# State-norm clamp computed on all 128 partitions, with the reciprocal written straight to PSUM in place of a spreading matmul

A Trainium2 kernel in raw Bass, reviewed for correctness before it was run.

## The reference

~~~python
import numpy as np
import jax
import jax.numpy as jnp
def _softmax(x, axis=-1):
    return jax.nn.softmax(x, axis=axis)
def _gelu(x):
    return jax.nn.gelu(x, approximate=True)
def _silu(x):
    return jax.nn.silu(x)
def _sigmoid(x):
    return jax.nn.sigmoid(x)
def _layernorm(x, axis=-1, eps=1e-05):
    m = jnp.mean(x, axis=axis, keepdims=True)
    v = jnp.var(x, axis=axis, keepdims=True)
    return (x - m) / jnp.sqrt(v + eps)
def _scatter_add(tgt, idx, src, axis=0):
    return tgt.at[idx].add(src)
def _segment_sum(src, seg, n):
    return jax.ops.segment_sum(src, seg, n)
kernel_name = 'mk_seq_preln_d1_jaxref_r8_3629d3'
def setup_inputs(seed: int=0):
    np.random.seed(seed)
    _w = jnp.asarray
    def _L0_attn_setup():
        import jax, jax.numpy as jnp
        import numpy as np
        D_MODEL = 128
        D_STATE = 16
        D_CONV = 4
        EXPAND = 2
        D_INNER = D_MODEL * EXPAND
        def soft_clamp(x, lo, hi, sharp):
            c = (hi + lo) / 2.0
            r = (hi - lo) / 2.0
            return jnp.tanh((x - c) / (r + 1e-08) * sharp) / sharp * r + c
        key = jax.random.key(seed)
        ks = jax.random.split(key, 9)
        B, L = (2, 128)
        x = jax.random.normal(ks[0], (B, L, D_MODEL), jnp.float32)
        norm_w = jnp.ones((D_MODEL,), jnp.float32)
        W_in = jax.random.normal(ks[1], (2 * D_INNER, D_MODEL), jnp.float32) * 0.02
        conv_w = jax.random.normal(ks[2], (D_INNER, 1, D_CONV), jnp.float32) * 0.02
        conv_b = jnp.zeros((D_INNER,), jnp.float32)
        W_dt = jax.random.normal(ks[3], (D_INNER, D_INNER), jnp.float32) * 0.02
        b_dt = jnp.full((D_INNER,), -2.0, jnp.float32)
        W_B = jax.random.normal(ks[4], (D_STATE, D_INNER), jnp.float32) * 0.02
        W_C = jax.random.normal(ks[5], (D_STATE, D_INNER), jnp.float32) * 0.02
        A_log = jax.random.normal(ks[6], (D_INNER, D_STATE), jnp.float32) * 0.1
        D_param = jnp.full((D_INNER,), 0.1, jnp.float32)
        W_out = jax.random.normal(ks[7], (D_MODEL, D_INNER), jnp.float32) * 0.02
        residual_scale = jnp.asarray(0.3, jnp.float32)
        return dict(x=x, norm_w=norm_w, W_in=W_in, conv_w=conv_w, conv_b=conv_b, W_dt=W_dt, b_dt=b_dt, W_B=W_B, W_C=W_C, A_log=A_log, D_param=D_param, W_out=W_out, residual_scale=residual_scale)
    _L0_attn_in = _L0_attn_setup()
    def _L0_ffn_setup():
        import jax, jax.numpy as jnp
        import numpy as np
        key = jax.random.key(seed)
        k1, k2, k3, k4 = jax.random.split(key, 4)
        B, T, M = (4, 256, 128)
        E, F = (16, 512)
        x = jax.random.normal(k1, (B, T, M), dtype=jnp.float32) * 0.02
        Wg = jax.random.normal(k2, (M, E), dtype=jnp.float32) * 0.02
        w1 = jax.random.normal(k3, (E, M, F), dtype=jnp.float32) * 0.02
        w2 = jax.random.normal(k4, (E, F, M), dtype=jnp.float32) * 0.02
        return {'x': x, 'Wg': Wg, 'w1': w1, 'w2': w2}
    _L0_ffn_in = _L0_ffn_setup()
    _d = {'L0_attn_x': _L0_attn_in['x'], 'L0_attn_norm_w': _L0_attn_in['norm_w'], 'L0_attn_W_in': _L0_attn_in['W_in'], 'L0_attn_conv_w': _L0_attn_in['conv_w'], 'L0_attn_conv_b': _L0_attn_in['conv_b'], 'L0_attn_W_dt': _L0_attn_in['W_dt'], 'L0_attn_b_dt': _L0_attn_in['b_dt'], 'L0_attn_W_B': _L0_attn_in['W_B'], 'L0_attn_W_C': _L0_attn_in['W_C'], 'L0_attn_A_log': _L0_attn_in['A_log'], 'L0_attn_D_param': _L0_attn_in['D_param'], 'L0_attn_W_out': _L0_attn_in['W_out'], 'L0_attn_residual_scale': _L0_attn_in['residual_scale'], 'L0_ffn_Wg': _L0_ffn_in['Wg'], 'L0_ffn_w1': _L0_ffn_in['w1'], 'L0_ffn_w2': _L0_ffn_in['w2']}
    _x0 = _d['L0_attn_x']
    _d['L0_attn_x'] = jax.random.normal(jax.random.fold_in(jax.random.key(seed), 1), (8, 512, 128), dtype=_x0.dtype)
    del _x0
    return _d
def reference(L0_attn_x, L0_attn_norm_w, L0_attn_W_in, L0_attn_conv_w, L0_attn_conv_b, L0_attn_W_dt, L0_attn_b_dt, L0_attn_W_B, L0_attn_W_C, L0_attn_A_log, L0_attn_D_param, L0_attn_W_out, L0_attn_residual_scale, L0_ffn_Wg, L0_ffn_w1, L0_ffn_w2):
    def _L0_attn_ref(x, norm_w, W_in, conv_w, conv_b, W_dt, b_dt, W_B, W_C, A_log, D_param, W_out, residual_scale):
        import jax, jax.numpy as jnp
        import numpy as np
        D_MODEL = 128
        D_STATE = 16
        D_CONV = 4
        EXPAND = 2
        D_INNER = D_MODEL * EXPAND
        def soft_clamp(x, lo, hi, sharp):
            c = (hi + lo) / 2.0
            r = (hi - lo) / 2.0
            return jnp.tanh((x - c) / (r + 1e-08) * sharp) / sharp * r + c
        B, L, _ = x.shape
        var = jnp.mean(x * x, axis=-1, keepdims=True)
        xn = x * jax.lax.rsqrt(var + 1e-06) * norm_w
        proj = xn @ W_in.T
        x_branch, gate = (proj[..., :D_INNER], proj[..., D_INNER:])
        xc = jax.lax.conv_general_dilated(jnp.swapaxes(x_branch, 1, 2), conv_w, (1,), [(D_CONV - 1, 0)], dimension_numbers=('NCH', 'OIH', 'NCH'), feature_group_count=D_INNER)
        xc = xc + conv_b[None, :, None]
        xc = jnp.swapaxes(xc, 1, 2)
        xc = xc * jax.nn.sigmoid(xc)
        dt = soft_clamp(jax.nn.softplus(xc @ W_dt.T + b_dt), 0.001, 0.1, 0.5)
        Bp = xc @ W_B.T
        Cp = xc @ W_C.T
        A = -jnp.exp(soft_clamp(A_log, -5.0, 5.0, 0.5))
        dt_A = soft_clamp(dt[..., None] * A[None, None], -8.0, 8.0, 0.5)
        dA = jnp.exp(dt_A)
        dB = dt[..., None] * Bp[:, :, None, :]
        h0 = jnp.zeros((B, D_INNER, D_STATE), jnp.float32)
        def step(h, inp):
            dA_t, dB_t, x_t, C_t, t = inp
            h = h * dA_t + dB_t * x_t[:, :, None]
            nrm = jnp.sqrt(jnp.sum(h * h, axis=(1, 2), keepdims=True))
            fac = jnp.minimum(20.0 / (nrm + 1e-08), 1.0)
            h = jnp.where(t % 10 == 0, h * fac, h)
            y = jnp.einsum('bdn,bn->bd', h, C_t) + D_param * x_t
            return (h, y)
        xs = (jnp.swapaxes(dA, 0, 1), jnp.swapaxes(dB, 0, 1), jnp.swapaxes(xc, 0, 1), jnp.swapaxes(Cp, 0, 1), jnp.arange(L))
        _, ys = jax.lax.scan(step, h0, xs)
        x_ssm = jnp.swapaxes(ys, 0, 1)
        x_out = x_ssm * (gate * jax.nn.sigmoid(gate)) @ W_out.T
        scale = jax.nn.sigmoid(residual_scale) * 0.5
        return x + scale * x_out
    def _L0_ffn_ref(x, Wg, w1, w2):
        import jax, jax.numpy as jnp
        import numpy as np
        d = x.shape[-1]
        xr = x.reshape(-1, d)
        S = xr.shape[0]
        E = Wg.shape[1]
        C = (S + E - 1) // E
        gate = jax.nn.softmax(xr @ Wg, axis=-1)
        idx = jnp.argmax(gate, axis=1)
        gates_s = jnp.take_along_axis(gate, idx[:, None], axis=1)[:, 0]
        onehot = jax.nn.one_hot(idx, E, dtype=jnp.int32)
        loc = jnp.sum((jnp.cumsum(onehot, axis=0) - 1) * onehot, axis=1)
        valid = loc < C
        loc_pad = jnp.minimum(loc, C)
        dispatched = jnp.zeros((E, C + 1, d), dtype=x.dtype).at[idx, loc_pad].set(xr)
        dispatched = dispatched[:, :C]
        h = jax.nn.relu(jnp.einsum('ecm,emf->ecf', dispatched, w1))
        expert_out = jnp.einsum('ecf,efm->ecm', h, w2)
        gathered = expert_out[idx, jnp.minimum(loc, C - 1)]
        combined = gathered * (gates_s * valid.astype(x.dtype))[:, None]
        return combined.reshape(x.shape)
    x = L0_attn_x
    x = x + _L0_attn_ref(_layernorm(x, axis=-1), L0_attn_norm_w, L0_attn_W_in, L0_attn_conv_w, L0_attn_conv_b, L0_attn_W_dt, L0_attn_b_dt, L0_attn_W_B, L0_attn_W_C, L0_attn_A_log, L0_attn_D_param, L0_attn_W_out, L0_attn_residual_scale)
    x = x + _L0_ffn_ref(_layernorm(x, axis=-1), L0_ffn_Wg, L0_ffn_w1, L0_ffn_w2)
    return x
_drawn_inputs = setup_inputs
def setup_inputs(seed=0):
    import zlib
    import numpy as np
    out = dict(_drawn_inputs(seed))
    spreads = {'L0_attn_norm_w': (1.0, 0.6),
     'L0_attn_conv_b': (0.0, 0.8),
     'L0_attn_b_dt': (-2.0, 0.6),
     'L0_attn_D_param': (0.10000000149011612, 0.6)}
    factors = {'L0_attn_W_in': 8.0,
     'L0_attn_conv_w': 8.0,
     'L0_attn_W_dt': 8.0,
     'L0_attn_W_B': 8.0,
     'L0_attn_W_C': 8.0,
     'L0_attn_A_log': 8.0,
     'L0_attn_W_out': 8.0,
     'L0_ffn_Wg': 8.0,
     'L0_ffn_w1': 8.0,
     'L0_ffn_w2': 8.0}
    for name, (base, spread) in spreads.items():
        noise = np.random.default_rng([zlib.crc32(name.encode()), seed]).standard_normal(out[name].shape)
        drawn = base * np.exp(spread * noise) if base else spread * noise
        out[name] = jnp.asarray(drawn.astype(out[name].dtype))
    for name, factor in factors.items():
        out[name] = (out[name] * factor).astype(out[name].dtype)
    return out
~~~

## The kernel before

This version passed the check below.

Parts that the change does not touch are left out, as marked.

~~~python
from contextlib import ExitStack
import concourse.bass as bass
from concourse import mybir
ALU = mybir.AluOpType
ACT = mybir.ActivationFunctionType
AX_X = mybir.AxisListType.X
F32 = mybir.dt.float32
BF16 = mybir.dt.bfloat16
I32 = mybir.dt.int32
P = 128
SEG = 10
SLOT = SEG + 1
SPW = 6
HALF = 3
WIN = SPW * SEG
COLS = WIN + 1
TAPS = 4
GRID = WIN + TAPS
RING = 3
LNK = 10
NO_TOKEN = 65536.0
MAX_NORM = 20.0
E_MAX = 2.0 ** 57
# ... lines 24 to 27 left out
def mamba_moe(nc, x, norm_w, W_in, conv_w, conv_b, W_dt, b_dt, W_B, W_C, A_log, D_param, W_out,
              residual_scale, Wg, w1, w2, out):
    B, T, DM = x.shape
    DI, NST = A_log.shape
    E, _, F = w1.shape
    H = DI // P
    RH = NST * B
    ROWS = H * RH
    NSEG = (T + SEG - 1) // SEG
    NWIN = (NSEG + SPW - 1) // SPW
    TILES = B * GRID // P
    TOK = B * T
    NT = TOK // P
    CAP = (TOK + E - 1) // E
    FC = F // P
    CT = CAP // P
    assert DM == P and TILES * P == 512 and CAP == 256 and NWIN == 9 and B * SEG * H == 160
    BS = B * SEG
    GRAN = [(0, 86), (86, 172), (172, ROWS)]
    CN, CP0 = 6, 12
    NP = NST - CP0
    with ExitStack() as ctx:
        def sb(name, shape, dt=F32):
            return ctx.enter_context(nc.sbuf_tensor(name, shape, dt))
        def sem(name):
            return ctx.enter_context(nc.semaphore(name))
        def dram(name, shape):
            return nc.dram_tensor(name, shape, F32, kind="Internal").ap()
        xpad = dram("xpad", (TOK + GRID, DM))
        b_d = dram("b_d", (NWIN, SPW, NST, BS))
        c_d = dram("c_d", (NWIN, SPW, NP, BS))
        cdg_d = dram("cdg_d", (2, SPW, CP0, CP0, BS))
        b0_d = dram("b0_d", (NST, B))
        xx_d = dram("xx_d", (NWIN, P, TILES * DM))
        rows_d = dram("rows_d", (TOK, 2 * DM))
        lg_d = dram("lg_d", (TOK, E))
        outr = out.rearrange("b t d -> (b t) d")
        ident = sb("ident", [P, P])
        bound_w = sb("bound_w", [P, 1])
        ones_w = sb("ones_w", [P, P])
        wT = sb("wT", [P, 18, P])
        conv_c = sb("conv_c", [P, H, TAPS])
        cbh = sb("cbh", [P, H])
        bdt = sb("bdt", [P, H])
        dpar = sb("dpar", [P, H])
        diag_d = sb("diag_d", [P, H, P])
        asc = sb("asc", [P, H, NST])
        nw = sb("nw", [P, 1])
        rs = sb("rs", [P, 1])
        wg_s = sb("wg_s", [P, E])
        half_e = sb("half_e", [B, 1])
        eps_rms = sb("eps_rms", [P, TILES])
        ones4 = sb("ones4", [P, TILES])
        minus4 = sb("minus4", [P, TILES])
        nmean2 = sb("nmean2", [P, TILES])
        nbias2 = sb("nbias2", [P, TILES])
        guard8 = sb("guard8", [B, 1])
        neghalf_e = sb("neghalf_e", [P, TILES])
        spb = sb("spb", [P, 1])
        pad = sb("pad", [P, 1])
        tri = sb("tri", [P, P])
        iota_i = sb("iota_i", [P, P], I32)
        z = sb("z", [P, H * NST * B * WIN])
        h = sb("h", [P, RING, ROWS * SLOT])
        bb = sb("bb", [P, RING, NST * BS])
        cc4 = sb("cc4", [P, RING, NP * BS])
        sqb = sb("sqb", [P, ROWS])
        s_p = sb("s_p", [P, B])
        s8 = sb("s8", [B, 1])
        nrm8 = sb("nrm8", [B, 1])
        nrt8 = sb("nrt8", [B, 1])
        fac8 = sb("fac8", [B, 1])
        xt = sb("xt", [P, TILES, DM])
        xx = sb("xx", [P, TILES, DM])
        xxr = sb("xxr", [P, TILES, DM])
        xnT = sb("xnT", [P, B, GRID])
        bst = sb("bst", [P, TILES, 6])
        mv = sb("mv", [P, TILES, 2])
        ve = sb("ve", [P, TILES])
        lnp = sb("lnp", [P, 9, TILES])
        bst2 = sb("bst2", [P, TILES, 6])
        mv2 = sb("mv2", [P, TILES, 2])
        ve2 = sb("ve2", [P, TILES])
        rstd2 = sb("rstd2", [P, TILES])
        thx = sb("thx", [P, H, B * COLS])
        xc = sb("xc", [P, 2, H, B * COLS])
        sgn = sb("sgn", [P, 2, H, B * COLS])
        dtb = sb("dtb", [P, 2, H, B * COLS])
        u = sb("u", [P, H, B * COLS])
        bsb = sb("bsb", [P, SPW, B, SEG])
        b0s = s_p
        b0b = sb("b0b", [P, NST, B])
        cs = sb("cs", [NST, SPW * BS])
        cdg = sb("cdg", [P, 2, CP0 * BS])
        yg = sb("yg", [P, 2, H, B, GRID])
        h2b = sb("h2b", [P, TILES, DM])
        h2T = sb("h2T", [P, TILES, P])
        lgb = sb("lgb", [P, TILES, E])
        scr = sb("scr", [P, 4736])
        ps = ctx.enter_context(nc.psum_tensor("ps", [P, 8, 512], F32))
        CB, YB, PA, PB = 4, 5, 6, 7
        NCOL = CN * BS
        FCOL = H * BS
        def cols(t, hf):
            return t[:, hf, :].rearrange("p (b c) -> p b c", b=B)
        def rows(t, r):
            return t[:, r, :].rearrange("p (r c) -> p r c", c=SLOT)
        def bank(k):
            return ps[:, k, :]
        def bankc(k):
            return ps[:, k, 0:B * COLS]
        def region(G):
            k = 2 * (G % 2)
            return ps[:, k:k + 2, :].rearrange("p k c -> p (k c)")
        zrow = z[:].rearrange("p (r b t) -> p r b t", r=H * NST, b=B)
        zall = z[:].rearrange("p (r t) -> p r t", t=WIN)
        nat = z[:, 0:18 * P].rearrange("p (k c) -> p k c", c=P)
        win_n = z[:, 18 * P:22 * P].rearrange("p (k c) -> p k c", c=P)
        ld_w = sem("ld_w"); ld_bc = sem("ld_bc"); ld_x = sem("ld_x"); ld_xx = sem("ld_xx")
        ld_bb = [sem(f"ld_bb{r}") for r in range(RING)]; ld_b0 = sem("ld_b0")
        ld_cc = [sem(f"ld_cc{r}") for r in range(RING)]
        ld_cd = [sem(f"ld_cd{r}") for r in range(2)]; st_cz = sem("st_cz"); st_cd = sem("st_cd")
        st_pad = sem("st_pad"); st_b = sem("st_b"); st_c = sem("st_c"); st_b0 = sem("st_b0"); st_xx = sem("st_xx")
        st_x1 = sem("st_x1"); st_lg = sem("st_lg")
        const_pool = sem("const_pool"); const_dve = sem("const_dve"); asc_s = sem("asc_s")
        taps_ready = sem("taps_ready"); wtr_done = sem("wtr_done"); w_ready = sem("w_ready")
        rs_s = sem("rs_s"); da_zero = sem("da_zero")
        ln_stat = sem("ln_stat"); ln_small = sem("ln_small"); xx_made = sem("xx_made"); xn_ready = sem("xn_ready")
        xT_done = sem("xT_done"); xnT_ready = sem("xnT_ready")
        xh_done = sem("xh_done"); g_done = sem("g_done"); x_read = sem("x_read"); tg_done = sem("tg_done")
        xc_ready = sem("xc_ready"); sg_made = sem("sg_made")
        dt_done = sem("dt_done"); bc_done = sem("bc_done"); dt_read = sem("dt_read"); e_capped = sem("e_capped")
        ln_step = sem("ln_step"); dt_step = sem("dt_step")
        cs_ready = sem("cs_ready"); bsb_ready = sem("bsb_ready"); b0_ready = sem("b0_ready")
        u_done = sem("u_done")
        tanh_done = sem("tanh_done")
        exp_done = sem("exp_done"); bm_done = sem("bm_done"); gscan = sem("gscan")
        sq_done = sem("sq_done"); nrm_done = sem("nrm_done"); red_done = sem("red_done")
        s8_ready = sem("s8_ready"); fac_done = sem("fac_done")
        pow_done = sem("pow_done"); nrt_done = sem("nrt_done"); rec_done = sem("rec_done")
        h0_ready = sem("h0_ready"); cb_done = sem("cb_done"); cm_done = sem("cm_done"); cp_done = sem("cp_done"); cp_step = sem("cp_step")
        y_done = sem("y_done"); yg_done = sem("yg_done"); pre_done = sem("pre_done")
        op_done = sem("op_done"); x1_done = sem("x1_done"); st2_done = sem("st2_done")
        rstd2_done = sem("rstd2_done"); h2_ready = sem("h2_ready"); h2T_done = sem("h2T_done")
        h2T_ready = sem("h2T_ready"); lg_done = sem("lg_done"); lg_ready = sem("lg_ready")
        stat_step = sem("stat_step"); stat2_step = sem("stat2_step")
        N_WLOAD = 11
        LAST_SEGS = NSEG - SPW * (NWIN - 1)
        LS = NSEG - 1
        def place_of(S):
            return S // SPW, S % SPW
        dAf = scr[:]
        hf_ = h[:].rearrange("p r c -> p (r c)")
        NS = E * CT
        def take(area, start, *shape):
            n = 1
            for d in shape:
                n *= d
            flat = area[:, start:start + n]
            names = "abcd"[:len(shape)]
            pat = " ".join(names)
            sizes = {c: d for c, d in zip(names, shape)}
            return (flat if len(shape) == 1 else flat.rearrange(f"p ({pat}) -> p {pat}", **sizes)), start + n
        WR = 4
        o = 0
        w1s, o = take(z, o, WR, F)
        w2s, o = take(z, o, WR, FC, DM)
        ohlo, o = take(z, o, NT * P // 2)
        ohlo = ohlo.bitcast(BF16).rearrange("p (k c) -> p k c", c=P)
        ohhi, o = take(z, o, NT * NS // 2)
        ohhi = ohhi.bitcast(BF16).rearrange("p (k c) -> p k c", c=NS)
        idw, o = take(z, o, NT * NS)
        idw = idw.bitcast(BF16).rearrange("p (k f c) -> p k f c", f=2, c=NS)
# ... lines 201 to 237 left out
        PRE, SLOTS, GATES = 0, 6, 7
# ... lines 239 to 250 left out
        LOCH = 4
# ... lines 252 to 265 left out
        def pool_tail(pool):
# ... lines 267 to 278 left out
            pool.wait_ge(hi_ready, 1)
            pool.tensor_tensor(idw[:, :, 1, :], ohhi, place.unsqueeze(2).to_broadcast([P, NT, NS]), ALU.mult).then_inc(places_in, 1)
            pool.wait_ge(st_x1, 96 * NWIN)
            pool.wait_ge(idx_ready, 1)
# ... lines 283 to 315 left out
        def dve_tail(dve):
# ... lines 317 to 331 left out
            step(dve.tensor_reduce(mx, v3(lga), AX_X, ALU.max))
            step(dve.tensor_tensor(v3(eq), v3(lga), mx.unsqueeze(2).to_broadcast([P, NT, E]), ALU.is_equal))
            step(dve.tensor_tensor(v3(cand), v3(eq), iom.unsqueeze(1).to_broadcast([P, NT, E]), ALU.mult))
            step(dve.tensor_reduce(im, v3(cand), AX_X, ALU.min))
            step(dve.tensor_tensor(e3(ohe), iom.unsqueeze(2).to_broadcast([P, E, NT]),
                                   im.unsqueeze(1).to_broadcast([P, E, NT]), ALU.is_equal))
            step(dve.tensor_tensor_scan(cum, keep, ohe, 0.0, ALU.mult, ALU.add))
            dve.tensor_copy(tot, e3(cum)[:, :, NT - 1]).then_inc(tot_ready, 1)
            dve.tensor_tensor(v3(em), v3(lga), mx.unsqueeze(2).to_broadcast([P, NT, E]), ALU.subtract).then_inc(em_ready, 1)
            dve.wait_ge(pre_mm, 1)
            dve.tensor_scalar(totp, ps[:, PRE, 0:E], -1.0, None, ALU.add).then_inc(pre_read, 1)
            dve.wait_ge(pre_read, 1)
            step(dve.tensor_tensor(e3(cand), e3(cum), totp.unsqueeze(2).to_broadcast([P, E, NT]), ALU.add))
            step(dve.tensor_tensor(cum, cand, ohe, ALU.mult))
            step(dve.tensor_reduce(loc, cum.rearrange("p (e k) -> p k e", k=NT), AX_X, ALU.add))
            step(dve.tensor_scalar(upper, loc, float(P), None, ALU.is_ge))
            dve.scalar_tensor_tensor(out=tile_no, in0=im, scalar=float(CT), in1=upper, op0=ALU.mult, op1=ALU.add)
            step(dve.scalar_tensor_tensor(out=lo, in0=upper, scalar=float(-P), in1=loc, op0=ALU.mult, op1=ALU.add))
            dve.tensor_tensor(ohhi, iot.unsqueeze(1).to_broadcast([P, NT, NS]),
                              tile_no.unsqueeze(2).to_broadcast([P, NT, NS]), ALU.is_equal).then_inc(hi_ready, 1)
            dve.wait_ge(hi_ready, 1)
            dve.tensor_tensor(idw[:, :, 0, :], ohhi, part1.unsqueeze(2).to_broadcast([P, NT, NS]), ALU.mult).then_inc(hi_ready, 1)
            for c in range(LOCH):
                kk = slice(c * NT // LOCH, (c + 1) * NT // LOCH)
                dve.tensor_tensor(ohlo[:, kk, :], iol.unsqueeze(1).to_broadcast([P, NT // LOCH, P]),
                                  lo[:, kk].unsqueeze(2).to_broadcast([P, NT // LOCH, P]),
                                  ALU.is_equal).then_inc(lo_ready, 1)
            dve.wait_ge(slots_done, 1)
# ... lines 360 to 362 left out
            step(dve.tensor_reduce(se, v3(ex), AX_X, ALU.add))
            step(dve.reciprocal(gw, se))
            for f in range(3):
                step(dve.tensor_copy(gparts[:, f, :], gw))
                if f < 2:
                    step(dve.tensor_tensor(gw, gw, gparts[:, f, :], ALU.subtract))
                dve.tensor_tensor(gtw[:, :, f, :], ohhi, gparts[:, f, :].unsqueeze(2).to_broadcast([P, NT, NS]),
                                  ALU.mult).then_inc(gtw_done, 1)
            step(dve.tensor_scalar(empty, held, 0.5, NO_TOKEN, ALU.is_lt, ALU.mult))
# ... lines 372 to 408 left out
        def pe_tail(pe):
            pe.wait_ge(tot_ready, 1)
            pe.matmul(ps[:, PRE, 0:E], tri[:], tot, start=True, stop=True).then_inc(pre_mm, 1)
            pe.wait_ge(hi_ready, 2)
            pe.wait_ge(places_in, 1)
# ... lines 414 to 425 left out
            def turn(e, k, loads):
                pe.wait_ge(gathered[k], 16 * CT * loads)
                at_least(pe, xeT_ready, e - 1)
                for t in range(CT):
                    ins = pe.transpose(ps[:, k % 2, t * P:(t + 1) * P], xs[:, k, t, 0:DM], ident[:])
                ins.then_inc(xeT_done, 1)
            def up(e, k, loads):
# ... lines 433 to 435 left out
                for c in range(FC):
# ... lines 437 to 440 left out
                    ins = pe.matmul(ps[:, 2 + 2 * q + c // 2, (c % 2) * CAP:(c % 2 + 1) * CAP],
                                    w1s[:, k, c * P:(c + 1) * P], xTs[:, q, :], start=True, stop=True)
                    if c % 2:
                        ins.then_inc(up_done, 1)
# ... lines 445 to 455 left out
            for _ in range(10):
                pe.matmul(ps[:, PRE, 0:P], ident[:], ident[:], start=True, stop=True)
            turn(0, 0, 1)
            up(0, 0, 1)
# ... lines 460 to 479 left out
        def _(sp):
# ... lines 481 to 490 left out
            sp.dma_start(z[:, 16 * P:18 * P], W_out).then_inc(ld_w, 16)
            sp.dma_start(cbh[:], conv_b.rearrange("(k p) -> p k", p=P), allow_slow_non_contiguous=True).then_inc(ld_w, 16)
            sp.dma_start(bdt[:], b_dt.rearrange("(k p) -> p k", p=P), allow_slow_non_contiguous=True).then_inc(ld_w, 16)
            sp.dma_start(dpar[:], D_param.rearrange("(k p) -> p k", p=P), allow_slow_non_contiguous=True).then_inc(ld_w, 16)
            sp.dma_start(asc[:], A_log.rearrange("(k p) n -> p k n", p=P)).then_inc(ld_w, 16)
            sp.dma_start(nw[:], norm_w.rearrange("(p o) -> p o", o=1)).then_inc(ld_w, 16)
            sp.dma_start(rs[:], residual_scale.unsqueeze(0).to_broadcast([P, 1])).then_inc(ld_w, 16)
            sp.dma_start(wg_s[:], Wg).then_inc(ld_w, 16)
            sp.wait_ge(const_dve, 5)
# ... lines 500 to 526 left out
            def spread_b(S):
# ... lines 528 to 530 left out
                sp.dma_start(bb[:, S % RING, :], b_d[w, s].rearrange("(o n) c -> o (n c)", o=1)
                             .to_broadcast([P, NST * BS])).then_inc(ld_bb[S % RING], 16)
            def load_cd(S):
                w, s = place_of(S)
# ... lines 535 to 538 left out
            def spread_cp(S):
# ... lines 540 to 542 left out
                sp.dma_start(cc4[:, S % RING, :], c_d[w, s].rearrange("(o n) c -> o (n c)", o=1)
                             .to_broadcast([P, NP * BS])).then_inc(ld_cc[S % RING], 16)
            def load_x(v):
                sp.wait_ge(xT_done, v)
# ... lines 547 to 576 left out
            sp.dma_start(b0b[:].rearrange("p n b -> p (n b)"),
                         b0_d.rearrange("(o n) b -> o (n b)", o=1).to_broadcast([P, NST * B])).then_inc(ld_b0, 16)
            store_bc(0)
            spread_b(0)
# ... lines 581 to 613 left out
        def _(pool):
            pool.memset(ident[:], 0.0).then_inc(const_pool, 1)
            pool.wait_ge(const_pool, 1)
            pool.affine_select(out=ident[:], in_=ident[:], compare_op=ALU.not_equal, fill=1.0, base=0,
                               pattern=[[-1, P]], channel_multiplier=1).then_inc(const_pool, 1)
            rstd, q, q2, q3, r2, r12, a1, nmean, nm12 = (lnp[:, k, :] for k in range(9))
# ... lines 620 to 655 left out
            def products(S):
                w, s = place_of(S)
                pool.wait_ge(u_done, w + 1)
                pool.wait_ge(ld_bb[S % RING], 16 * (S // RING + 1))
                at_least(pool, y_done, S - RING + 1)
                at_least(pool, h0_ready, S - RING + 2)
                hr = rows(h, S % RING)
                nn = NST // 2
                for hf in range(H):
                    us = cols(u, hf)[:, :, SEG * s + 1:SEG * s + 1 + SEG]
                    for n0 in (0, nn):
                        o = hr[:, hf * RH + n0 * B:hf * RH + (n0 + nn) * B, 1:SLOT]
                        pool.tensor_tensor(
                            o.rearrange("p (n b) t -> p n b t", b=B),
                            us.unsqueeze(1).to_broadcast([P, nn, B, SEG]),
                            bb[:, S % RING, n0 * BS:(n0 + nn) * BS].rearrange("p (n b t) -> p n b t", b=B, t=SEG),
                            ALU.mult).then_inc(bm_done, 1)
            def c_last(S):
# ... lines 674 to 676 left out
                pool.tensor_tensor(m, m, cc4[:, S % RING, :].rearrange("p (r t) -> p r t", t=SEG)
                                   .unsqueeze(1).to_broadcast([P, H, NP * B, SEG]), ALU.mult).then_inc(cp_step, 1)
                pool.wait_ge(cp_step, 2 * S + 1)
                a, b = m[:, :, 0:2 * B, :], m[:, :, 2 * B:4 * B, :]
# ... lines 681 to 684 left out
            def root(k):
                pool.wait_ge(s8_ready, k + 1)
                pool.tensor_tensor(nrm8[:], s8[:], half_e[:], ALU.pow).then_inc(pow_done, 1)
                pool.wait_ge(pow_done, k + 1)
                pool.tensor_tensor(nrt8[:], nrm8[:], guard8[:], ALU.add).then_inc(nrt_done, 1)
            def out_pool(o):
                pool.wait_ge(st2_done, o + 1)
# ... lines 692 to 709 left out
            for hf in range(H):
                pool.tensor_tensor(sqb[:, hf * RH:(hf + 1) * RH].rearrange("p (n b) -> p n b", b=B),
                                   cols(u, hf)[:, :, 0].unsqueeze(1).to_broadcast([P, NST, B]),
                                   b0b[:], ALU.mult).then_inc(pre_done, 1)
            root(0)
# ... lines 715 to 743 left out
        def _(act):
# ... lines 745 to 772 left out
            def silu_x(v, hf):
                if hf == 0:
                    at_least(act, xc_ready, v)
                    at_least(act, y_done, SPW * (v - 1))
                    at_least(act, u_done, v - 1)
                act.wait_ge(xh_done, 2 * v + hf + 1)
# ... lines 779 to 930 left out
        def _(dve):
            dve.memset(xt[:], 0.0).then_inc(const_dve, 1)
            dve.memset(bound_w[:], 1.0 / MAX_NORM ** 2).then_inc(const_dve, 1)
            dve.memset(half_e[:], 0.5).then_inc(const_dve, 1)
            dve.memset(neghalf_e[:], -0.5).then_inc(const_dve, 1)
            dve.memset(eps_rms[:], 1e-6)
            dve.memset(ones4[:], 1.0)
            dve.memset(minus4[:], -1.0)
            dve.memset(guard8[:], 1e-8 / MAX_NORM)
            dve.memset(spb[:], -0.0505 * 0.5 / 0.0495)
            dve.memset(z[:, 14 * P:16 * P], 0.0).then_inc(const_dve, 1)
# ... lines 942 to 954 left out
                dve.wait_ge(step, 2 * (v + 1))
                dve.tensor_scalar(e1[:], m2[:, :, 1], 1e-5, None, ALU.add).then_inc(done, 1)
            def ln_in(v):
                ln_stats(v, xt, bst, mv, ve, ld_x, 32 * (v + 1), stat_step, ln_stat)
            def norm_x(v):
                dve.wait_ge(ln_small, LNK * (v + 1))
                at_least(dve, st_xx, 16 * v)
                for i in range(TILES):
                    ins = dve.tensor_scalar(xx[:, i, :], xt[:, i, :], lnp[:, 6, i:i + 1], lnp[:, 1, i:i + 1],
                                            ALU.mult, ALU.add)
                ins.then_inc(xx_made, 1)
                for i in range(TILES):
                    ins = dve.tensor_scalar(xt[:, i, :], xt[:, i, :], lnp[:, 5, i:i + 1], lnp[:, 8, i:i + 1],
                                            ALU.mult, ALU.add)
                ins.then_inc(xn_ready, 1)
            def make_xc(v):
                for hf in range(H):
                    dve.wait_ge(x_read, 2 * v + hf + 1)
                    ins = dve.scalar_tensor_tensor(out=xc[:, v % 2, hf, :], in0=thx[:, hf, :], scalar=1.0,
                                                   in1=xc[:, v % 2, hf, :], op0=ALU.add, op1=ALU.mult)
                ins.then_inc(xc_ready, 1)
            def cap_e(v):
                dve.wait_ge(dt_read, 2 * (v + 1))
                dve.tensor_scalar(dtb[:, v % 2], dtb[:, v % 2], E_MAX, None, ALU.min).then_inc(e_capped, 1)
            def make_gate(v, hf):
                dve.wait_ge(tg_done, 2 * v + hf + 1)
                dve.scalar_tensor_tensor(out=sgn[:, v % 2, hf, :], in0=sgn[:, v % 2, hf, :], scalar=1.0,
                                         in1=bankc((PA, PB)[hf]), op0=ALU.add, op1=ALU.mult).then_inc(sg_made, 1)
            def sum_squares(k):
                dve.wait_ge(sq_done, k + 1)
                dve.tensor_reduce(s_p[:], sqb[:].rearrange("p (b r) -> p b r", b=B), AX_X,
                                  ALU.add).then_inc(red_done, 1)
            def take_norm(k):
                dve.wait_ge(nrm_done, k + 1)
                dve.tensor_copy(s8[:], ps[0:B, CB, NCOL:NCOL + 1]).then_inc(s8_ready, 1)
            def factor(k):
                dve.wait_ge(nrt_done, k + 1)
                dve.reciprocal(fac8[:], nrt8[:]).then_inc(rec_done, 1)
            def restart(k, last):
                dve.wait_ge(fac_done, k + 1)
                at_least(dve, y_done, k - RING + 1)
                dve.scalar_tensor_tensor(
                    out=rows(h, k % RING)[:, :, 0].rearrange("p (r b) -> p r b", b=B),
                    in0=ps[:, YB, FCOL:FCOL + B].unsqueeze(1).to_broadcast([P, H * NST, B]), scalar=1.0,
                    in1=last.rearrange("p (r b) -> p r b", b=B), op0=ALU.min, op1=ALU.mult).then_inc(h0_ready, 1)
            def gate_y(S):
                w, s = place_of(S)
                dve.wait_ge(y_done, S + 1)
                dve.wait_ge(sg_made, 2 * (w + 1))
                if s == 0:
                    at_least(dve, op_done, w - 1)
                dve.tensor_tensor(
                    yg[:, w % 2].rearrange("p h b t -> p (h b) t")[:, :, 3 + SEG * s:3 + SEG * (s + 1)],
                    ps[:, YB, 0:H * BS].rearrange("p (r t) -> p r t", t=SEG),
                    sgn[:, w % 2].rearrange("p h (b c) -> p (h b) c", c=COLS)[:, :, SEG * s:SEG * (s + 1)],
                    ALU.mult).then_inc(yg_done, 1)
            def scan(S, g):
                G = 3 * S + g
                dve.wait_ge(exp_done, G + 1)
                dve.wait_ge(bm_done, 4 * S + (2, 3, 4)[g])
                if g == 0:
                    dve.wait_ge(h0_ready, S + 1)
                r0, r1 = GRAN[g]
                hs = h[:, S % RING, r0 * SLOT:r1 * SLOT]
                dve.tensor_tensor_scan(hs, region(G)[:, 0:(r1 - r0) * SLOT], hs, 0.0, ALU.mult, ALU.add).then_inc(gscan, 1)
            def c_mult(S, j):
                dve.wait_ge(cb_done, 2 * S + j + 1)
                dve.wait_ge(gscan, 3 * (S + 1))
                m = rows(h, S % RING).rearrange("p (f r) t -> p f r t", f=H)[:, :, j * CN * B:(j + 1) * CN * B, 0:SEG]
                dve.tensor_tensor(m, m, ps[:, CB, 0:NCOL].rearrange("p (r t) -> p r t", t=SEG)
                                  .unsqueeze(1).to_broadcast([P, H, CN * B, SEG]), ALU.mult).then_inc(cm_done, 1)
            def add_out(o):
                dve.wait_ge(op_done, o + 1)
                dve.wait_ge(ld_xx, 16 * (o + 1))
# ... lines 1029 to 1052 left out
            for hf in range(H):
                dve.tensor_scalar(diag_d[:, hf, :], ident[:], dpar[:, hf:hf + 1], None, ALU.mult).then_inc(rs_s, 1)
            ln_in(1)
            dve.wait_ge(w_ready, 2)
# ... lines 1057 to 1075 left out
            for S in range(NSEG):
                w, s = place_of(S)
                v1, v2, o = w + 1, w + 2, w - 1
                prep, out_ = v1 < NWIN, o >= 0
                last = S + 1 == NSEG
                scan(S, 0)
                if S > 0:
# ... lines 1083 to 1091 left out
                if s == 3 and prep:
                    make_gate(v1, 0)
                if not last:
                    sum_squares(S + 1)
                if S > 0:
                    gate_y(S - 1)
                if not last:
                    take_norm(S + 1)
                c_mult(S, 0)
# ... lines 1101 to 1108 left out
                if s == 4 and w + 3 < NWIN:
                    ln_in(w + 3)
                if not last:
                    factor(S + 1)
                    restart(S + 1, rows(h, S % RING)[:, :, SEG])
# ... lines 1114 to 1121 left out
        def _(pe):
# ... lines 1123 to 1126 left out
            for g in range(5):
                for k in range(4 * g, min(4 * g + 4, 18)):
                    ins = pe.transpose(ps[:, g, (k % 4) * P:(k % 4 + 1) * P], nat[:, k, :], ident[:])
                ins.then_inc(wtr_done, 1)
            def turn_x(v):
# ... lines 1132 to 1134 left out
                for i in range(TILES):
                    ins = pe.transpose(ps[:, PA, i * P:(i + 1) * P], xt[:, i, :], ident[:])
                ins.then_inc(xT_done, 1)
            def project_x(v, hf, k0=0, k1=TAPS):
# ... lines 1139 to 1149 left out
            def project_gate(v, hf):
# ... lines 1151 to 1158 left out
                pe.matmul(bankc((PA, PB)[hf]), wT[:, 8 + hf, :], xnT[:, :, 3:GRID],
                          start=True, stop=True).then_inc(g_done, 1)
            def project_dt(v, hf):
                pe.wait_ge(xc_ready, v + 1)
# ... lines 1163 to 1171 left out
            def project_out(o):
                if o == NWIN - 1:
                    pe.wait_ge(yg_done, NSEG)
                    pe.wait_ge(x1_done, o)
                else:
                    pe.wait_ge(yg_done, SPW * (o + 1))
                    if o + 2 < NWIN:
                        pe.wait_ge(dt_read, 2 * (o + 2) + 1)
                    else:
                        pe.wait_ge(sg_made, 2 * (o + 1) + 1)
                for i in range(TILES):
                    for hf in range(H):
                        ins = pe.matmul(ps[:, PA, i * P:(i + 1) * P],
                                        yg[:, o % 2, hf].rearrange("p b t -> p (b t)")[:, i * P:(i + 1) * P],
                                        wT[:, 16 + hf, :], start=(hf == 0), stop=(hf == H - 1))
                ins.then_inc(op_done, 1)
            def turn_h2(o):
                pe.wait_ge(h2_ready, o + 1)
                if o + 2 < NWIN:
                    pe.wait_ge(sg_made, 2 * (o + 3))
                else:
                    pe.wait_ge(sg_made, 2 * NWIN)
                    pe.wait_ge(lg_ready, o)
                for i in range(TILES):
                    ins = pe.transpose(ps[:, PB, i * P:(i + 1) * P], h2b[:, i, :], ident[:])
                ins.then_inc(h2T_done, 1)
            def route(o):
                pe.wait_ge(h2T_ready, o + 1)
                for i in range(TILES):
                    ins = pe.matmul(ps[:, PB, i * E:(i + 1) * E], h2T[:, i, :], wg_s[:], start=True, stop=True)
                ins.then_inc(lg_done, 1)
            def norm_sum(k):
                pe.wait_ge(red_done, k + 1)
                at_least(pe, h0_ready, k)
                pe.matmul(ps[0:B, CB, NCOL:NCOL + 1], s_p[:], bound_w[:], start=True, stop=True).then_inc(nrm_done, 1)
            def norm_spread(k):
                pe.wait_ge(rec_done, k + 1)
                pe.matmul(ps[:, YB, FCOL:FCOL + B], fac8[:, 0:1].to_broadcast([B, P]), ident[0:B, 0:B],
                          start=True, stop=True).then_inc(fac_done, 1)
            def spread_c(S, j):
                if j == 0:
                    pe.wait_ge(ld_cd[S % 2], 16 * (S // 2 + 1))
                at_least(pe, cm_done, 2 * S + j)
                pe.matmul(ps[:, CB, 0:NCOL], ones_w[:], cdg[:, S % 2, j * NCOL:(j + 1) * NCOL],
                          start=True, stop=True).then_inc(cb_done, 1)
            def sum_states(S, n0, n1):
                hr = rows(h, S % RING).rearrange("p (f r) t -> p f r t", f=H)
                for n in range(n0, n1):
                    pe.matmul(ps[:, YB, 0:H * BS], ident[:], hr[:, :, n * B:(n + 1) * B, 0:SEG],
                              start=(n == 0), stop=False)
            def sum_first(S):
                pe.wait_ge(cm_done, 2 * S + 1)
                pe.wait_ge(h0_ready, min(S + 2, NSEG))
                at_least(pe, yg_done, S)
                sum_states(S, 0, CN)
                pe.wait_ge(cp_done, S + 1)
                sum_states(S, CP0, CP0 + 1)
            def sum_rest(S):
                w, s = place_of(S)
                pe.wait_ge(cm_done, 2 * S + 2)
                sum_states(S, CN, CP0)
                for hf in range(H):
                    ins = pe.matmul(ps[:, YB, hf * BS:(hf + 1) * BS], diag_d[:, hf, :],
                                    xc[:, w % 2, hf, :].rearrange("p (b c) -> p b c", c=COLS)[:, :, SEG * s:SEG * (s + 1)],
                                    start=False, stop=(hf == H - 1))
                ins.then_inc(y_done, 1)
            turn_x(0)
            pe.wait_ge(w_ready, 2)
            pe.wait_ge(const_dve, 7)
            pe.wait_ge(asc_s, 4)
            for hf in range(H):
                project_x(0, hf)
            for hf in range(H):
                project_dt(0, hf)
            project_bc(0)
            for hf in range(H):
                project_gate(0, hf)
            turn_x(1)
            norm_sum(0)
            norm_spread(0)
            for hf in range(H):
                project_x(1, hf)
            pe.wait_ge(rs_s, 4)
            for S in range(NSEG):
                w, s = place_of(S)
                v1, v2, o = w + 1, w + 2, w - 1
                prep, ln, out_ = v1 < NWIN, v2 < NWIN, o >= 0
                last = S + 1 == NSEG
                if S > 0:
                    sum_first(S - 1)
                spread_c(S, 0)
                if S > 0:
                    sum_rest(S - 1)
                if s == 1 and prep:
                    project_dt(v1, 1)
                if s == 2 and prep:
                    project_bc(v1)
                if s == 3 and ln:
                    turn_x(v2)
                if s == 4:
                    if ln:
                        project_x(v2, 0, 2, 4)
                    if out_:
                        turn_h2(o)
                if s == 5 and ln:
                    project_x(v2, 1, 0, 2)
                if not last:
                    norm_sum(S + 1)
                if s == 0 and prep:
                    project_dt(v1, 0)
                if s == 1 and out_:
                    project_out(o)
                if s == 2 and prep:
                    project_gate(v1, 0)
                if s == 3 and ln:
                    project_x(v2, 0, 0, 2)
                if s == 5 and ln:
                    project_x(v2, 1, 2, 4)
                if not last:
                    norm_spread(S + 1)
                spread_c(S, 1)
                if s == 2 and prep:
                    project_gate(v1, 1)
                if s == 4 and out_:
                    route(o)
            sum_first(NSEG - 1)
            sum_rest(NSEG - 1)
            turn_h2(NWIN - 2)
            route(NWIN - 2)
            project_out(NWIN - 1)
            turn_h2(NWIN - 1)
            route(NWIN - 1)
            pe_tail(pe)
_INS = ['L0_attn_x', 'L0_attn_norm_w', 'L0_attn_W_in', 'L0_attn_conv_w', 'L0_attn_conv_b', 'L0_attn_W_dt',
        'L0_attn_b_dt', 'L0_attn_W_B', 'L0_attn_W_C', 'L0_attn_A_log', 'L0_attn_D_param', 'L0_attn_W_out',
        'L0_attn_residual_scale', 'L0_ffn_Wg', 'L0_ffn_w1', 'L0_ffn_w2']
def kernel(**inputs):
    import numpy as _np
    import concourse.bacc as _bacc
    from concourse import mybir as _mybir
    from concourse.bass_utils import run_bass_kernel_spmd as _run
    nc = _bacc.Bacc("TRN2", target_bir_lowering=False, num_devices=1)
    arrays, args = {}, []
    for name in _INS:
        a = _np.ascontiguousarray(inputs[name])
        if a.ndim == 0:
            a = a.reshape(1)
        arrays[f"in_{name}_dram"] = a
        args.append(nc.dram_tensor(f"in_{name}_dram", a.shape, _mybir.dt.from_np(a.dtype), kind="ExternalInput").ap())
    shape = inputs['L0_attn_x'].shape
    args.append(nc.dram_tensor("out_0_dram", shape, _mybir.dt.float32, kind="ExternalOutput").ap())
    mamba_moe(nc, *args)
    r = _run(nc, [arrays], core_ids=[0])
    return r.results[0]["out_0_dram"]
~~~

## The change

Every tenth token the SSM state is scaled by min(20/(norm+1e-8), 1) per batch. The new version multiplies an all-partition broadcast of `bound_w` by `s_p`, so the squared norm arrives on all 128 partitions at once as [P, B]. Root, guard and reciprocal then run on [P, B] tiles, and VectorE writes the factor into the YB columns that `restart` already reads. This removes the `norm_spread` matmul, its semaphore and one TensorE round trip from the serial chain between segments.

~~~diff
--- before.py
+++ after.py
@@ -74,15 +74,15 @@
         asc = sb("asc", [P, H, NST])
         nw = sb("nw", [P, 1])
         rs = sb("rs", [P, 1])
         wg_s = sb("wg_s", [P, E])
-        half_e = sb("half_e", [B, 1])
+        half_e = sb("half_e", [P, B])
         eps_rms = sb("eps_rms", [P, TILES])
         ones4 = sb("ones4", [P, TILES])
         minus4 = sb("minus4", [P, TILES])
         nmean2 = sb("nmean2", [P, TILES])
         nbias2 = sb("nbias2", [P, TILES])
-        guard8 = sb("guard8", [B, 1])
+        guard8 = sb("guard8", [P, B])
         neghalf_e = sb("neghalf_e", [P, TILES])
         spb = sb("spb", [P, 1])
         pad = sb("pad", [P, 1])
         tri = sb("tri", [P, P])
@@ -92,12 +92,11 @@
         bb = sb("bb", [P, RING, NST * BS])
         cc4 = sb("cc4", [P, RING, NP * BS])
         sqb = sb("sqb", [P, ROWS])
         s_p = sb("s_p", [P, B])
-        s8 = sb("s8", [B, 1])
-        nrm8 = sb("nrm8", [B, 1])
-        nrt8 = sb("nrt8", [B, 1])
-        fac8 = sb("fac8", [B, 1])
+        s8 = sb("s8", [P, B])
+        nrm8 = sb("nrm8", [P, B])
+        nrt8 = sb("nrt8", [P, B])
         xt = sb("xt", [P, TILES, DM])
         xx = sb("xx", [P, TILES, DM])
         xxr = sb("xxr", [P, TILES, DM])
         xnT = sb("xnT", [P, B, GRID])
@@ -162,9 +161,9 @@
         u_done = sem("u_done")
         tanh_done = sem("tanh_done")
         exp_done = sem("exp_done"); bm_done = sem("bm_done"); gscan = sem("gscan")
         sq_done = sem("sq_done"); nrm_done = sem("nrm_done"); red_done = sem("red_done")
-        s8_ready = sem("s8_ready"); fac_done = sem("fac_done")
+        s8_ready = sem("s8_ready")
         pow_done = sem("pow_done"); nrt_done = sem("nrt_done"); rec_done = sem("rec_done")
         h0_ready = sem("h0_ready"); cb_done = sem("cb_done"); cm_done = sem("cm_done"); cp_done = sem("cp_done"); cp_step = sem("cp_step")
         y_done = sem("y_done"); yg_done = sem("yg_done"); pre_done = sem("pre_done")
         op_done = sem("op_done"); x1_done = sem("x1_done"); st2_done = sem("st2_done")
@@ -985,14 +984,15 @@
                 dve.tensor_reduce(s_p[:], sqb[:].rearrange("p (b r) -> p b r", b=B), AX_X,
                                   ALU.add).then_inc(red_done, 1)
             def take_norm(k):
                 dve.wait_ge(nrm_done, k + 1)
-                dve.tensor_copy(s8[:], ps[0:B, CB, NCOL:NCOL + 1]).then_inc(s8_ready, 1)
+                dve.tensor_copy(s8[:], ps[:, CB, NCOL:NCOL + B]).then_inc(s8_ready, 1)
             def factor(k):
                 dve.wait_ge(nrt_done, k + 1)
-                dve.reciprocal(fac8[:], nrt8[:]).then_inc(rec_done, 1)
+                at_least(dve, y_done, k - 1)
+                dve.reciprocal(ps[:, YB, FCOL:FCOL + B], nrt8[:]).then_inc(rec_done, 1)
             def restart(k, last):
-                dve.wait_ge(fac_done, k + 1)
+                dve.wait_ge(rec_done, k + 1)
                 at_least(dve, y_done, k - RING + 1)
                 dve.scalar_tensor_tensor(
                     out=rows(h, k % RING)[:, :, 0].rearrange("p (r b) -> p r b", b=B),
                     in0=ps[:, YB, FCOL:FCOL + B].unsqueeze(1).to_broadcast([P, H * NST, B]), scalar=1.0,
@@ -1202,13 +1202,9 @@
                 ins.then_inc(lg_done, 1)
             def norm_sum(k):
                 pe.wait_ge(red_done, k + 1)
                 at_least(pe, h0_ready, k)
-                pe.matmul(ps[0:B, CB, NCOL:NCOL + 1], s_p[:], bound_w[:], start=True, stop=True).then_inc(nrm_done, 1)
-            def norm_spread(k):
-                pe.wait_ge(rec_done, k + 1)
-                pe.matmul(ps[:, YB, FCOL:FCOL + B], fac8[:, 0:1].to_broadcast([B, P]), ident[0:B, 0:B],
-                          start=True, stop=True).then_inc(fac_done, 1)
+                pe.matmul(ps[:, CB, NCOL:NCOL + B], bound_w[:, 0:1].to_broadcast([P, P]), s_p[:], start=True, stop=True).then_inc(nrm_done, 1)
             def spread_c(S, j):
                 if j == 0:
                     pe.wait_ge(ld_cd[S % 2], 16 * (S // 2 + 1))
                 at_least(pe, cm_done, 2 * S + j)
@@ -1247,9 +1243,8 @@
             for hf in range(H):
                 project_gate(0, hf)
             turn_x(1)
             norm_sum(0)
-            norm_spread(0)
             for hf in range(H):
                 project_x(1, hf)
             pe.wait_ge(rs_s, 4)
             for S in range(NSEG):
@@ -1286,10 +1281,8 @@
                 if s == 3 and ln:
                     project_x(v2, 0, 0, 2)
                 if s == 5 and ln:
                     project_x(v2, 1, 2, 4)
-                if not last:
-                    norm_spread(S + 1)
                 spread_c(S, 1)
                 if s == 2 and prep:
                     project_gate(v1, 1)
                 if s == 4 and out_:
~~~

## The check

The check is the build for the chip, then a run in the instruction-level simulator with its race detector on. The run must end, and the outputs must be finite and agree with the reference within bounds. The ways it can end:

A. it passes
B. a data race: two accesses to the same memory (SBUF, PSUM or DRAM) that nothing orders, a PSUM bank conflict among them
C. a semaphore race: a wait that different increments can meet, or an increment or clear that is not ordered with a wait and can change what the wait sees
D. deadlock or hang: instructions wait on each other for ever, whether the build finds the cycle, the simulator stops, or the run times out
E. NaN or inf turns up in an output or on the way
F. wrong values: finite, but they differ from the reference by more than the check allows
G. a read of memory that was never written or still holds another tile's data, or an access out of bounds
H. the build refuses the kernel: no space, an operand or instruction that the hardware rules do not allow, or a check of the builder such as low-precision accumulation
I. the chip stops the program with an error

## The review, before the run

**Algebra and shapes.** `bound_w[:, 0:1].to_broadcast([P, P])` as the stationary operand and `s_p` [P, 8] as the moving one give out[m, b] = sum_p s_p[p, b]/400 on every partition m. Power 0.5, plus 1e-8/20, then reciprocal gives 20/(norm+1e-8), as before. The output covers columns 480:488 of CB, inside the 512-column bank. The old code already used a zero-step stationary operand (`fac8`). `half_e` and `guard8` are memset over their whole new shape. VectorE may write fp32 to PSUM.

**Space.** The visible SBUF tensors total about 211,692 bytes per partition against about 212,800 usable. The change adds 136 bytes before any padding. It is tight but fits.

**YB in the loop.** `factor(S+1)` writes columns 160:168 after y_done >= S, which is `sum_rest(S-1)`. The next TensorE write there is `sum_first(S)`. It waits `h0_ready, min(S + 2, NSEG)`, which only `restart(S+1)` supplies. For k=0 and k=1 the y_done wait is vacuous, but no visible matmul touches YB before `sum_first(0)`. The final segment waits for h0_ready = NSEG, which also holds.

**Same-engine and Pool order.** `restart` waits `rec_done, k + 1` before reading what the reciprocal wrote. `s8`, `nrm8` and `nrt8` are reused only after the s8_ready → pow_done → nrt_done chain. `s_p` is rewritten only after `take_norm` has waited for nrm_done. No new cycle appears: `gate_y(S-1)` had already waited for y_done S before `factor(S+1)`.

**CB in the loop.** `take_norm(S+1)` reads CB before `c_mult(S, 0)` on VectorE. `spread_c(S, 1)` waits cm_done >= 2S+1, so it follows that read. `spread_c(S, 0)` for S >= 1 waits cm_done >= 2S, which comes after `take_norm(S)` from the previous trip. `norm_sum(S+1)` follows `spread_c(S, 0)` on TensorE, so it comes after `c_mult(S-1, 1)`.

**CB before the loop.** This place deserves the least trust. `norm_sum(0)` writes CB and VectorE `take_norm(0)` reads CB 480:488. The next TensorE write to CB is `spread_c(0, 0)`, columns 0:480 on all partitions. Its guard is `at_least(pe, cm_done, 2 * S + j)`, which is zero for S=0, j=0, so nothing is waited for. Its other wait, `ld_cd[0]`, is an input load.

Previously `norm_spread(0)` stood between the two with `pe.wait_ge(rec_done, k + 1)`. The chain take_norm(0) → s8_ready → Pool → nrt_done → reciprocal → rec_done → TensorE closed the read. With it deleted, TensorE goes from `norm_sum(0)` through `project_x(1, hf)` and `pe.wait_ge(rs_s, 4)` to `spread_c(0, 0)`. The visible VectorE increments of rs_s come from building `diag_d`, before `ln_in(1)`.

A hidden wait in `project_x` could close the gap only if it names the increment of the copy in `take_norm(0)` or an event that follows it, on VectorE or through a chain of waits on other engines. A wait on sg_made would most naturally name `make_gate(0, 1)`, likely placed earlier. The columns are disjoint, but the Trainium skill's PSUM page says two engines on one bank and quadrant collide even at different columns. The code respects this elsewhere: `sum_first` waits for h0_ready although `restart` reads other YB columns.

In time, eight fp32 matmuls of 488 columns separate the pair. A check of actual overlap would therefore see nothing; a check of ordering would.

**Other waits lost with `norm_spread`.** `project_gate` and `route` ran in places without it before (window 0, the tail), so they must carry their own waits. `project_x(1, 1)` on PB after `make_gate(0, 1)` is a second, smaller doubt.

**Counts.** rec_done rises once per k and is waited on as k+1. No visible line still uses fac_done or fac8.

Chances: A 0.39, B 0.50, C 0.01, D 0.03, E 0.01, F 0.02, G 0.01, H 0.02, I 0.01.

Forecast: B

## The result

The version failed with a data race.

~~~text
PsumBankConflict: PSUM bank conflict (core 0): PE WRITE(ps) and the earlier DVE READ(ps) both use PSUM bank 4, partitions 0-31, and nothing orders them: the earlier instruction is DVE instruction #75 and engine PE is only synchronized with DVE instructions through #74. Two engines may not access one 2048-byte PSUM bank within the same 32-partition quadrant at the same time, reads included and whether or not their bytes overlap (here partitions 0-127 on DVE and 0-127 on PE): the bank is one single-ported RAM per partition and the hardware does not arbitrate. On trn2 the NEFF runs to completion and NRT reports TRAINIUM_NC_ERROR_TYPE_PSUM_COLLISION (NRT_EXEC_COMPLETED_WITH_ERR, code 1004), a colliding read can return corrupted data and a colliding Activation or DVE write is mostly dropped; measured for every pairing of a PE write, an Activation read or write and a DVE read or write in one block, clean across quadrants and across banks. Order the two with a semaphore wait, or put them on different banks. (neuron-cc's scheduler fences such pairs, in a pass concourse does not run; Tile serializes the accesses to each PSUM bank.)
Prior Instruction I-4144 : DVE TensorCopy wait:S[nrm_done]>=1 out=[dt.float32@s8_set:[[8, 128], [1, 8]]] in=[dt.float32@ps_set+2528:[[4096, 128], [1, 8]]]  update:S[s8_ready]++1
Current Instruction I-6308 :  PE Matmult wait:S[ld_cd0]>=16 out=[dt.float32@ps_set+2048:[[4096, 128], [1, 480]]] in=[dt.float32@cdg_set:[[1920, 128], [1, 480]], dt.float32@ones_w_set:[[128, 128], [1, 128]]] start_tensor_calc=True stop_tensor_calc=True tile_size=(128, 128) tile_position=(0, 0)  update:S[cb_done]++1
~~~

## The repair

A later version passed the same check. Against the failing version:

~~~diff
--- before.py
+++ after.py
@@ -1202,18 +1202,20 @@
                 ins.then_inc(lg_done, 1)
             def norm_sum(k):
                 pe.wait_ge(red_done, k + 1)
                 at_least(pe, h0_ready, k)
                 pe.matmul(ps[:, CB, NCOL:NCOL + B], bound_w[:, 0:1].to_broadcast([P, P]), s_p[:], start=True, stop=True).then_inc(nrm_done, 1)
             def spread_c(S, j):
                 if j == 0:
                     pe.wait_ge(ld_cd[S % 2], 16 * (S // 2 + 1))
                 at_least(pe, cm_done, 2 * S + j)
+                if S == 0 and j == 0:
+                    pe.wait_ge(s8_ready, 1)
                 pe.matmul(ps[:, CB, 0:NCOL], ones_w[:], cdg[:, S % 2, j * NCOL:(j + 1) * NCOL],
                           start=True, stop=True).then_inc(cb_done, 1)
             def sum_states(S, n0, n1):
                 hr = rows(h, S % RING).rearrange("p (f r) t -> p f r t", f=H)
                 for n in range(n0, n1):
                     pe.matmul(ps[:, YB, 0:H * BS], ident[:], hr[:, :, n * B:(n + 1) * B, 0:SEG],
                               start=(n == 0), stop=False)
             def sum_first(S):
                 pe.wait_ge(cm_done, 2 * S + 1)
~~~

## Why

**The two accesses.** The message names a VectorE read and a TensorE write on PSUM bank 4, which is `CB`.

- The read waits for `nrm_done`>=1, starts at `ps_set+2528` and raises `s8_ready`. Since 2528 = 4·512 + 480, this is column `NCOL` of `CB`. It is the copy in `take_norm(0)`: `dve.tensor_copy(s8[:], ps[:, CB, NCOL:NCOL + B])`.
- The write goes to `ps_set+2048`, 480 columns wide, from the start of `cdg`, and waits only for `ld_cd0`>=16. In `spread_c`, `16 * (S // 2 + 1)` equals 16 with `S % 2` zero only for S = 0. The offset j·NCOL is zero, so j = 0. This is `spread_c(0, 0)`.

The columns are disjoint, 0:480 against 480:488, but both accesses cover partitions 0-127 of one bank.

**Why nothing orders them.** The guard in `spread_c` is `at_least(pe, cm_done, 2 * S + j)`. For S = 0 and j = 0 it asks for zero, and the printed instruction carries no `cm_done` wait. The other wait is for the load of `cdg`.

Before the change, TensorE ran `norm_spread(0)` between `norm_sum(0)` and the loop. That helper began with `pe.wait_ge(rec_done, k + 1)`. The reciprocal that raises `rec_done` waits for `nrt_done`. Pool raises that after its wait on `s8_ready`, which the copy itself raises. TensorE therefore could not reach `spread_c(0, 0)` before the copy ended.

The change deleted `norm_spread`, and this ordering went with it. The remaining waits, including `pe.wait_ge(rs_s, 4)` and any in the lines of `project_x` left out above, bring TensorE only up to VectorE instruction #74. The copy is #75.

**Why only the first trip.** For S >= 1, `spread_c(S, 0)` needs `cm_done` >= 2S. Each segment gives two such increments. On VectorE `c_mult(S-1, 0)` already stands after `take_norm(S)`, so the wait covers the read. `spread_c(S, 1)` needs 2S+1, which `c_mult(S, 0)` supplies after `take_norm(S+1)`. Only S = 0, j = 0 has no earlier `c_mult` to lean on.

**The repair.** It adds two lines in `spread_c`: `if S == 0 and j == 0:` and `pe.wait_ge(s8_ready, 1)`. Among the printed lines only `take_norm` raises `s8_ready`. Its first increment is attached to the copy in `take_norm(0)`, so it fires when the read is complete. TensorE then issues the write afterwards. This is a real ordering of the two accesses, not a way around the checker.

It closes no cycle. The copy waits for `norm_sum(0)`, which precedes `spread_c(0, 0)` in TensorE's own order. The repair has no other changed lines. The version with it passed, so the reciprocal written to `YB` and the all-partition norm matmul did not have to change.

**Not settled.** The output does not identify instruction #74. A cure by putting the norm columns in another bank was not run.

## On a chip

Yes, if the two accesses met in time: the Trainium skill's PSUM page reports that a TensorE write with a VectorE read in one bank and quadrant raises `PSUM_COLLISION`, mostly with wrong data in the read, even at disjoint columns. A bad read here could spoil the first segment's clamp factor. The `project_x(1, hf)` matmuls stand between the pair in TensorE's order, so an overlap needs VectorE to run late; no chip run is shown.

## The review in hindsight

The forecast was right and named the pair that the tool reported. What decided it was evaluating `at_least(pe, cm_done, 2 * S + j)` at S = 0, j = 0, finding zero, and then asking what had stood between `norm_sum(0)` and `spread_c(0, 0)` before. It followed the deleted `rec_done` wait back to the copy, and it treated disjoint columns of one bank as a conflict.

The second doubt, `project_x(1, 1)` on PB after `make_gate(0, 1)`, turned out empty: the repaired version passed without touching either.

## What to carry to other kernels

When an instruction is deleted, list the waits it carried and what each ordered on its engine, beyond its own data. Here a wait for a reciprocal also protected an unrelated bank. Evaluate guards of the form "at least a·S + j" at the first trip, where they can come to zero and then order nothing. Count PSUM conflicts by bank and quadrant: disjoint columns do not make two engines independent.
